# A change to a kernel

A Trainium2 kernel in raw Bass for eight cores. Each change is traced through the code before it is run; then its result is given, and at the end why.

## The inputs

From the reference program:

~~~python
kernel_name = 'mk_adaln_ffn_d2_seqx_r4_e9cbd0'
~~~

The reference program's inputs, by name, type and shape, before any split over the cores:

~~~text
x: float32 [64, 64, 1024]
cond_128: float32 [64, 128]
fside_S_0: float32 [64]
L0_cond_W0: float32 [128, 128]
L0_cond_b0: float32 [128]
L0_cond_W1: float32 [128, 128]
L0_cond_b1: float32 [128]
L0_cond_W2: float32 [128, 8]
L0_cond_b2: float32 [8]
L0_cond_weight: float32 [8, 64, 64, 1]
L0_cond_bias_k: float32 [8, 64]
L0_ffn_A: float32 [64, 16, 1024]
L0_ffn_B: float32 [64, 1024, 16]
L0_ffn_Wr: float32 [64, 1024]
L1_cond_weight: float32 [64, 16, 9]
L1_cond_c_weight: float32 [64, 128]
L1_ffn_qw: int32 [1024, 1024]
L1_ffn_sw: float32 []
L1_ffn_bias: float32 [1024]
~~~

## The kernel

This version passes the check below. Parts that the changes do not touch are left out, as marked.

~~~python
import numpy as np
import concourse.bass as bass
from concourse import mybir
from contextlib import ExitStack
NCORES = 8
def adaln_ffn_core(nc, x, xa, mlp, rowvec, mixk, wr, a1, an, b, q, conv_taps, sw, bias, out):
    f32, f32r, bf16, i32 = mybir.dt.float32, mybir.dt.float32r, mybir.dt.bfloat16, mybir.dt.int32
    ALU, ACT, AX = mybir.AluOpType, mybir.ActivationFunctionType, mybir.AxisListType
    P = 128
    T, _, L = x.shape
    NG, CG = 4, 16
    C = NG * CG
    BT = P // C
    NB = BT * T
    NK = rowvec.shape[1] - C - P - T
    ROWS = T * P
    E = HID = P
    LC = L // P
    KX = wr.shape[1] // LC
    JC = an.shape[0]
    R = JC * P // KX
    D = NO = L
    HALF = 512
    KH = JC // 2
    SCALING = 32.0 / R
    LOWEST = -3.4028234663852886e38
    PH = P // CG
    M = L // PH
    PAD = 4
    NQ = 2
    OG = C // NG
# ... lines 32 to 34 left out
    WK = 0
    CW = WK + C * NK
    OWN = CW + C
    DIAG = OWN + BT
    BIAS_K = DIAG + NK
    BIAS_OWN = BIAS_K + P
    MIXK = BIAS_OWN + NK
    with ExitStack() as ctx:
        base = -(-nc.sbuf_base // 64) * 64
        SIZE = {f32: 4, f32r: 4, i32: 4, bf16: 2}
        free = [base]
        def sb(name, shape, dt=f32, at=free):
            size = SIZE[dt]
            for n in shape[1:]:
                size *= n
            here = at[0]
            at[0] += -(-size // 32) * 32
            return nc.alloc_sbuf_tensor_at(name, shape, dt, offset=here)
        xb_at = [free[0]]
        xb = sb("xb", [P, T, L])
        xb_end = free[0]
        NRAW = 4
        raw_at = [free[0]]
        raw = [sb(f"raw{i}", [P, L]) for i in range(NRAW)]
        xt_at = [free[0]]
        hg_hi = sb("hg_hi", [P, JC, ROWS], f32r)
        hg_lo = sb("hg_lo", [P, JC, ROWS], f32r)
        xt_end = free[0]
        late_at = [free[0]]
# ... lines 64 to 72 left out
        slots4_at = [free[0]]
        x1_ph = sb("x1_ph", [P, PH, M])
        x1_ph_end = free[0]
        b_hi = sb("b_hi", [P, JC, D], f32r)
        b_hi_end = free[0]
        b_lo = sb("b_lo", [P, JC, D], bf16)
        b_lo_end = free[0]
        NLATE = 3
# ... lines 81 to 85 left out
        runs_at = [free[0]]
        runs = sb("runs", [P, BT * NG, M + 1])
        bias_bc = sb("bias_bc", [P, NO])
        g_t = sb("g_t", [P, ROWS])
        ctx_bc = sb("ctx_bc", [P, ROWS])
        agg_b = sb("agg_b", [P, T, P])
        rs_t = sb("rs_t", [P, JC])
        sw_bc = sb("sw_bc", [P, 1])
        ident = sb("ident", [P, P])
        assert free[0] <= nc.sbuf_usable_end
        x_hi = sb("x_hi", [P, LC, ROWS], f32r, xt_at)
        x_lo = sb("x_lo", [P, LC, ROWS], f32r, xt_at)
        assert xt_at[0] <= xt_end
        slots_at, slots2_at = [b_hi_end - JC * D * 4], [b_lo_end - JC * D * 2]
        slots = (raw + [sb(f"slot{i}", [P, L], f32, slots_at) for i in range(JC - NLATE)]
                 + [sb(f"slot{i}", [P, L], f32, slots2_at) for i in range(JC - NLATE, JC - NLATE + 2)]
                 + [sb(f"slot{i}", [P, L], f32, slots3_at) for i in range(JC - NLATE + 2, JC - NLATE + 4)]
                 + [sb(f"slot{JC - NLATE + 4}", [P, L], f32, slots4_at)])
        assert slots3_at[0] <= taps_end and slots4_at[0] <= x1_ph_end
# ... lines 105 to 107 left out
        runs_lo = sb("runs_lo", [P, BT * NG, M + 1], bf16, late_at)
        z = sb("z", [P, PH, P], f32, late_at)
        z_hi = [sb("z_hi0", [P, PH, P], f32r, late_at), sb("z_hi1", [P, PH, P], f32r, raw_at)]
        z_lo = [sb("z_lo0", [P, PH, P], f32r, late_at), sb("z_lo1", [P, PH, P], f32r, raw_at)]
        taps_raw = sb("taps_raw", [P, NQ, NG, P], f32, runs_at)
        assert late_at[0] <= late_end
        wr_parts = sb("wr_parts", [P, LC, 2 * KX], f32r, xb_at)
        wr_raw = sb("wr_raw", [P, LC, KX], f32, xb_at)
        bias_terms = sb("bias_terms", [P, T, P], f32, xb_at)
        bias_lo_at = [xb_at[0]]
        bias_lo = sb("bias_lo", [P, T, P], f32r, bias_lo_at)
        sc_t = sb("sc_t", [P, ROWS], f32, xb_at)
        agg_w = sb("agg_w", [P, T, P], f32, xb_at)
        prod = sb("prod", [P, 2, C, NK], f32, xb_at)
        assert xb_at[0] <= xb_end
        bias_hi = sb("bias_hi", [P, T, P], f32r, stage_at)
        ones_r = sb("ones_r", [P, P], f32r, stage_at)
        assert stage_at[0] <= stage_end
        mlp_sb = sb("mlp_sb", [P, NB + 2 * HID + 2 + NK], f32, early_at)
        mixk_sb = sb("mixk_sb", [P, MIXK], f32, early_at)
        rowvec_sb = sb("rowvec_sb", [NB, NK + C + P + T], f32, early_at)
        h_mlp = sb("h_mlp", [HID, 2, NB], f32, early_at)
        ones = sb("ones", [P, P], f32, early_at)
# ... lines 131 to 157 left out
        ctx_rows = nc.dram_tensor("ctx_rows", [NB, C], f32, kind="Internal").ap()
        x1_phases = nc.dram_tensor("x1_phases", [T, PH, P, M], f32, kind="Internal").ap()
        ps = ctx.enter_context(nc.psum_tensor("ps", [P, 8, HALF], f32))
        P0 = (0, 1, 2, 3)
        SC_T, SMALL, AGG_B = 4, 5, 7
        MLP, LOGITS, ATT, CTX = 0, 2 * NB, 2 * NB + NK, 2 * NB + (1 + T) * NK
        P1 = (6, 7, 0, 4)
        SC, RSW, G_T = 0, T * KX, 1
        MIX = ((2, 3, 4, 5), (6, 7, 0, 1), (6, 7, 0, 1), (6, 7, 0, 1))
        X1 = (2, 3)
        Z = (4, 6)
        Y = (0, 1)
        def sem(name):
            return ctx.enter_context(nc.semaphore(name))
        mlp_in, rowvec_in, mixk_in = sem("mlp_in"), sem("rowvec_in"), sem("mixk_in")
        x_in = [sem(f"x_in{t}") for t in range(T)]
        wr_in, taps_in, bias_in = sem("wr_in"), sem("taps_in"), sem("bias_in")
        raw_in = [sem(f"raw_in{i}") for i in range(len(slots))]
        zeroed, consts, filler_sb = sem("zeroed"), sem("consts"), sem("filler_sb")
# ... lines 177 to 182 left out
        mix_step, agg_w_sb, agg_hi_sb, agg_lo_sb = sem("mix_step"), sem("agg_w_sb"), sem("agg_hi_sb"), sem("agg_lo_sb")
        ones_r_sb, bias_hi_sb, bias_lo_sb = sem("ones_r_sb"), sem("bias_hi_sb"), sem("bias_lo_sb")
        bias_terms_sb, agg_b_ps, agg_b_sb = sem("bias_terms_sb"), sem("agg_b_ps"), sem("agg_b_sb")
        ctx_ps, ctx_sb, ctx_out, ctx_in = sem("ctx_ps"), sem("ctx_sb"), sem("ctx_out"), sem("ctx_in")
        b_own_step = sem("b_own_step")
        wr_hi_sb, wr_lo_sb, rsw_sb, rs_sb = sem("wr_hi_sb"), sem("wr_lo_sb"), sem("rsw_sb"), sem("rs_sb")
# ... lines 189 to 195 left out
        hg_hi_sb, hg_lo_sb = sem("hg_hi_sb"), sem("hg_lo_sb")
        x1_ps, x1_ph_sb, x1_sb, x1_bias = sem("x1_ps"), sem("x1_ph_sb"), sem("x1_sb"), sem("x1_bias")
        x1_phases_in = [sem(f"x1_phases_in{t}") for t in range(T)]
        runs_in = [sem(f"runs_in{t}") for t in range(T)]
# ... lines 200 to 203 left out
        LOADS = [(("xa", 0), 4), (("xa", 1), 5), (("xa", 2), 6), (("xa", 3), 7), (("xa", 4), 8), (("xa", 5), 9),
# ... lines 205 to 210 left out
        ORDER = [load for load, _ in LOADS]
        SLOT = dict(LOADS)
        SOURCE = {"xa": xa, "a1": a1, "an": an, "b": b, "q": q}
        def users(which, n):
            place = ORDER.index((which, n))
            return [load for load in ORDER[:place] if SLOT[load] == SLOT[which, n]]
        def raw_of(which, n):
            return slots[SLOT[which, n]]
        def raw_arrived(which, n):
            return raw_in[SLOT[which, n]], 16 * (len(users(which, n)) + 1)
        def upper(plane):
            return plane.bitcast(bf16).rearrange("p (n two) -> p n two", two=2)[:, :, 1]
        def a_lo_of(c):
            return a_lo[:, c, :]
        def a1_raw(c):
            return raw_of("a1", c // 2)[:, c % 2 * HALF:(c % 2 + 1) * HALF]
        def pair(t, half):
            at = MIX[t][2 * half]
            return ps[:, at:at + 2, :].rearrange("p k n -> p (k n)").rearrange("p (c u n) -> p c u n", u=2, n=P)
        block = ctx.enter_context(nc.Block())
        @block.sync
        def _(sp):
            def raw_free(which, n):
                if which == "xa":
                    sp.wait_ge(x_lo_sb, n + 1)
                    sp.wait_ge(a0_lo_sb, n + 1)
                elif which == "a1":
                    sp.wait_ge(a1_lo_sb, 2 * n + 2)
                elif which == "an":
                    sp.wait_ge(rs_sb, n + 1)
                elif which == "b":
                    sp.wait_ge(b_lo_sb, n + 1)
                else:
                    sp.wait_ge(q_sb, n + 1)
            def load(which, n):
                if users(which, n):
                    raw_free(*users(which, n)[-1])
                slot = SLOT[which, n]
                dst = slots[slot][:, :]
                sp.dma_start(dst.bitcast(i32) if which == "q" else dst, SOURCE[which][n, :, :]).then_inc(raw_in[slot], 16)
            load("xa", 0)
            load("xa", 1)
            load("xa", 2)
            sp.dma_start(mixk_sb[:, :], mixk).then_inc(mixk_in, 16)
            load("xa", 3)
            load("xa", 4)
            sp.dma_start(wr_raw[:, :, :].rearrange("p c k -> p (c k)"), wr).then_inc(wr_in, 16)
            for c in range(5, LC):
                load("xa", c)
            for n in range(LC // 2):
                load("a1", n)
# ... lines 262 to 274 left out
            sp.wait_ge(rsw_sb, 1)
            sp.wait_ge(agg_b_ps, 1)
            sp.dma_start(xb[:, 1, :], x[1, :, :]).then_inc(x_in[1], 16)
            sp.wait_ge(sc_ps, 1)
# ... lines 279 to 283 left out
            sp.dma_start(taps_raw[:, :, :, :].rearrange("p q g n -> p (q g n)"), conv_taps).then_inc(taps_in, 16)
            sp.dma_start(sw_bc[:, :], sw.broadcast_to([P, 1])).then_inc(bias_in, 16)
            sp.dma_start(bias_bc[:, :], bias.broadcast_to([P, NO])).then_inc(bias_in, 16)
            sp.dma_start(ctx_bc[:, :], ctx_rows.rearrange("(one b) o -> one (b o)", one=1)
                         .broadcast_to([P, NB * C])).then_inc(ctx_in, 16)
            for n in range(LC):
                load("q", n)
            def to_runs(t):
                sp.wait_ge(x1_ph_sb, 2 * (t + 1))
                sp.dma_start(x1_phases[t].rearrange("h r m -> r h m"), x1_ph[:, :, :]).then_inc(x1_phases_in[t], 16)
                if t == 0:
                    sp.wait_ge(runs_zeroed, 2)
                else:
                    sp.wait_ge(runs_lo_sb, BT * t)
                sp.wait_ge(x1_phases_in[t], 16)
                for lo, m0 in ((0, 1), (PAD, 0)):
                    sp.dma_start(runs[lo * CG:(lo + PAD) * CG, :, m0:m0 + M],
                                 x1_phases[t, PAD - lo:2 * PAD - lo, :, :].rearrange("h (c a) m -> (h c) a m", c=CG)).then_inc(runs_in[t], 16)
            def store(t):
                for h in range(2):
                    sp.wait_ge(y_sb, 2 * t + h + 1)
                    hs = slice(h * HALF, (h + 1) * HALF)
                    sp.dma_start(out[t, :, hs], xb[:, t, hs]).then_inc(y_out, 16)
            for t in range(T):
                to_runs(t)
# ... lines 309 to 312 left out
        def _(pool):
            pool.memset(ident[:, :], 0.0).then_inc(zeroed, 1)
            pool.wait_ge(zeroed, 1)
            pool.affine_select(out=ident[:, :], in_=ident[:, :], compare_op=ALU.not_equal, fill=1.0,
                               base=0, pattern=[[-1, P]], channel_multiplier=1).then_inc(consts, 1)
            pool.memset(ones[:, :], 1.0).then_inc(consts, 1)
            def add_bias(t):
                pool.wait_ge(x1_sb, 2 * (t + 1))
                pool.tensor_tensor(xb[:, t, :], xb[:, t, :], bias_bc[:, :], ALU.add).then_inc(x1_bias, 1)
            pool.wait_ge(mixk_in, 16)
            pool.wait_ge(att_own_sb, 2)
            pool.tensor_tensor(bias_terms[:, :, :], mixk_sb[:, BIAS_K:BIAS_K + P].unsqueeze(1).broadcast_to([P, T, P]),
                               att_own[:, :].unsqueeze(2).broadcast_to([P, T, P]), ALU.mult).then_inc(bias_terms_sb, 1)
            pool.wait_ge(bias_in, 32)
            for t in range(T):
                add_bias(t)
        @block.scalar
        def _(act):
            act.dma_start(mlp_sb[:, :], mlp).then_inc(mlp_in, 16)
            act.dma_start(rowvec_sb[:, :], rowvec).then_inc(rowvec_in, 16)
            act.wait_ge(consts, 1)
            act.activation(warm[:, :], ident[:, 0:1], ACT.Gelu)
            act.wait_ge(mlp_in, 16)
            for n, at in enumerate((B0, B1)):
                act.wait_ge(hid_ps, n + 1)
                act.activation(h_mlp[:, n, :], ps[:, SMALL, MLP + n * NB:MLP + (n + 1) * NB], ACT.Gelu,
                               bias=mlp_sb[:, at:at + 1]).then_inc(hid_sb, 1)
            def xa_lead(c):
                act.wait_ge(*raw_arrived("xa", c))
                act.activation(x_hi[:, c, :], raw_of("xa", c)[:, 0:ROWS], ACT.Copy).then_inc(x_hi_sb, 1)
                if c >= 1:
                    act.activation(a_hi[:, c, :], raw_of("xa", c)[:, ROWS:ROWS + HALF], ACT.Copy).then_inc(a0_hi_sb, 1)
            def a_lead(c):
                if c < LC - 1:
                    act.wait_ge(step_ps, c + 1)
                else:
                    act.wait_ge(p_ps, T)
                act.wait_ge(*raw_arrived("a1", c // 2))
                act.activation(a_hi[:, c, :], a1_raw(c), ACT.Copy).then_inc(a1_hi_sb, 1)
            def row_sum(n):
                act.wait_ge(*raw_arrived("an", n))
                act.activation(raw_of("an", n)[:, :], raw_of("an", n)[:, :], ACT.Copy,
                               accum_out=rs_t[:, n:n + 1]).then_inc(rs_sb, 1)
            def p_lead(half, t):
                act.wait_ge(p_ps, T * half + t + 1)
                act.activation(p_hi[:, t, half * HALF:(half + 1) * HALF], ps[:, (P0, P1)[half][t], :],
                               ACT.Copy).then_inc(p_hi_sb, 1)
            def agg_lead(t):
                act.wait_ge(agg_w_sb, t + 1)
                act.activation(agg_hl[:, t, 0, :], agg_w[:, t, :], ACT.Copy).then_inc(agg_hi_sb, 1)
            def b_lead(n):
                act.wait_ge(*raw_arrived("b", n))
                if n == 0:
                    act.wait_ge(a1_lo_sb, LC)
                elif n <= 4:
                    act.wait_ge(rs_sb, n)
                if n >= JC - NLATE:
                    act.wait_ge(sc_ps, 1)
                act.activation(b_hi[:, n, :], raw_of("b", n)[:, :], ACT.Copy).then_inc(b_hi_sb, 1)
            def q_float(n):
                act.wait_ge(*raw_arrived("q", n))
                act.activation(q_hi[:, n, :], raw_of("q", n)[:, :].bitcast(i32), ACT.Copy).then_inc(q_sb, 1)
            def hg_lead(t, half):
                act.wait_ge(hg_sb, 2 * t + half + 1)
                act.activation(hg_hi[:, half * KH:(half + 1) * KH, t * P:(t + 1) * P], stage[:, half, :, :],
                               ACT.Copy).then_inc(hg_hi_sb, 1)
            def runs_lead(t):
                act.wait_ge(runs_in[t], 32)
                if t >= 1:
                    act.wait_ge(conv_ps, BT * t)
                for bt in range(BT):
                    gs = slice(bt * NG, (bt + 1) * NG)
                    act.activation(runs_hi[:, gs, :], runs[:, gs, :], ACT.Copy).then_inc(runs_hi_sb, 1)
            def z_lead(t):
                act.wait_ge(z_sb, BT * (t + 1))
                if t >= 2:
                    act.wait_ge(y_ps, 2 * (t - 1))
                for h in range(2):
                    hs = slice(h * PH // 2, (h + 1) * PH // 2)
                    act.activation(z_hi[t % 2][:, hs, :], z[:, hs, :], ACT.Copy).then_inc(z_hi_sb, 1)
            xa_lead(0)
            xa_lead(1)
# ... lines 395 to 400 left out
            act.wait_ge(wr_in, 16)
            act.activation(wr_parts[:, :, 0:KX], wr_raw[:, :, :], ACT.Copy).then_inc(wr_hi_sb, 1)
            xa_lead(5)
            xa_lead(6)
            xa_lead(7)
            act.wait_ge(consts, 2)
            act.activation(ones_r[:, :], ones[:, :], ACT.Copy).then_inc(ones_r_sb, 1)
            act.wait_ge(bias_terms_sb, 1)
            act.activation(bias_hi[:, :, :], bias_terms[:, :, :], ACT.Copy).then_inc(bias_hi_sb, 1)
            a_lead(0)
            a_lead(1)
            a_lead(2)
            agg_lead(0)
            a_lead(3)
            a_lead(4)
            agg_lead(1)
            act.wait_ge(agg_b_ps, 1)
            act.activation(agg_b[:, :, :].rearrange("p t n -> p (t n)"), ps[:, AGG_B, :], ACT.Copy).then_inc(agg_b_sb, 1)
            a_lead(5)
            row_sum(0)
            agg_lead(2)
            row_sum(1)
            a_lead(6)
            row_sum(2)
            agg_lead(3)
            act.wait_ge(sc_t_ps, 1)
            act.activation(sc_t[:, :], ps[:, SC_T, :], ACT.Copy).then_inc(sc_t_sb, 1)
            row_sum(3)
            a_lead(7)
            for t in range(T):
                p_lead(0, t)
            b_lead(0)
            row_sum(4)
            row_sum(5)
            p_lead(1, 0)
            row_sum(6)
            act.wait_ge(gate_step, 2)
            act.activation(s_exp, s_exp, ACT.Exp).then_inc(gate_exp, 1)
            row_sum(7)
            b_lead(1)
            b_lead(2)
# ... lines 442 to 446 left out
            act.wait_ge(g_t_ps, 1)
            act.activation(g_t[:, :], ps[:, G_T, :], ACT.Copy).then_inc(g_t_sb, 1)
            b_lead(6)
            hg_lead(0, 0)
            hg_lead(0, 1)
            b_lead(7)
            p_lead(1, 3)
            hg_lead(1, 0)
            hg_lead(1, 1)
            act.wait_ge(b_lo_sb, JC)
            act.wait_ge(taps_in, 16)
            act.activation(taps[:, :, :, 0, :], taps_raw[:, :, :, :], ACT.Copy).then_inc(taps_hi_sb, 1)
            act.wait_ge(p_ps, 2 * T)
            act.wait_ge(h_ps, 8)
            for n in range(LC):
                q_float(n)
            hg_lead(2, 0)
            hg_lead(2, 1)
            hg_lead(3, 0)
            hg_lead(3, 1)
            act.wait_ge(h_ps, 4 * T)
            for t in range(T):
                runs_lead(t)
                z_lead(t)
        @block.vector
        def _(dve):
            dve.memset(filler[:, :], 1.0).then_inc(filler_sb, 1)
            def xa_rest(c):
                dve.wait_ge(x_hi_sb, c + 1)
                dve.tensor_tensor(x_lo[:, c, :], raw_of("xa", c)[:, 0:ROWS], x_hi[:, c, :].bitcast(f32),
                                  ALU.subtract).then_inc(x_lo_sb, 1)
                if c == 0:
                    dve.wait_ge(a0_first_sb, 1)
                else:
                    dve.wait_ge(a0_hi_sb, c)
                dve.tensor_tensor(a_lo_of(c), raw_of("xa", c)[:, ROWS:ROWS + HALF], a_hi[:, c, :].bitcast(f32),
                                  ALU.subtract).then_inc(a0_lo_sb, 1)
            def a_rest(c):
                dve.wait_ge(a1_hi_sb, c + 1)
                dve.tensor_tensor(a_lo_of(c), a1_raw(c), a_hi[:, c, :].bitcast(f32), ALU.subtract).then_inc(a1_lo_sb, 1)
            def mix_terms(t):
                kernels = mixk_sb[:, WK:WK + C * NK].rearrange("p (o k) -> p o k", k=NK)
                dve.tensor_tensor(prod[:, t % 2, :, :], kernels, att[:, t, :].unsqueeze(1).broadcast_to([P, C, NK]),
                                  ALU.mult).then_inc(mix_step, 1)
            def mix_sum(t):
                dve.wait_ge(mix_step, 2 * t + 1)
                dve.tensor_reduce(agg_sum[:, t % 2, :], prod[:, t % 2, :, :], AX.X, ALU.add).then_inc(mix_step, 1)
                dve.wait_ge(mix_step, 2 * t + 2)
                dve.tensor_tensor(agg_w[:, t, :].rearrange("p (c b g) -> p c b g", b=BT, g=NG),
                                  agg_sum[:, t % 2, :].rearrange("p (c g) -> p c g", g=NG).unsqueeze(2).broadcast_to([P, CG, BT, NG]),
                                  mixk_sb[:, OWN:OWN + BT].unsqueeze(1).unsqueeze(3).broadcast_to([P, CG, BT, NG]),
                                  ALU.mult).then_inc(agg_w_sb, 1)
            def agg_rest(t):
                dve.wait_ge(agg_hi_sb, t + 1)
                dve.tensor_tensor(agg_hl[:, t, 1, :], agg_w[:, t, :], agg_hl[:, t, 0, :].bitcast(f32),
                                  ALU.subtract).then_inc(agg_lo_sb, 1)
            def p_rest(half, t):
                ks = slice(half * HALF, (half + 1) * HALF)
                dve.wait_ge(p_hi_sb, T * half + t + 1)
                dve.tensor_tensor(p_lo[:, t, ks], ps[:, (P0, P1)[half][t], :], p_hi[:, t, ks].bitcast(f32),
                                  ALU.subtract).then_inc(p_lo_sb, 1)
            def gated_sum(t):
                for half in range(2):
                    if t >= 1:
                        dve.wait_ge(hg_lo_sb, 2 * (t - 1) + half + 1)
                    dve.wait_ge(h_ps, 4 * t + 2 * half + 2)
                    for c in range(KH):
                        n = half * KH + c
                        last = dve.scalar_tensor_tensor(out=stage[:, half, c, :], in0=agg_b[:, t, :], scalar=rs_t[:, n:n + 1],
                                                        in1=pair(t, half)[:, c, 0, :], op0=ALU.mult, op1=ALU.add)
                    last.then_inc(h_lead, 1)
                for half in range(2):
                    dve.wait_ge(h_lead, 2 * t + half + 1)
                    dve.tensor_tensor(stage[:, half, :, :], pair(t, half)[:, :, 1, :], stage[:, half, :, :],
                                      ALU.add).then_inc(h_sum, 1)
            def gated(t):
                ts = slice(t * P, (t + 1) * P)
                for half in range(2):
                    dve.wait_ge(h_sum, 2 * t + half + 1)
                    dve.tensor_tensor(stage[:, half, :, :], stage[:, half, :, :],
                                      g_t[:, ts].unsqueeze(1).broadcast_to([P, KH, P]), ALU.mult).then_inc(hg_sb, 1)
            def hg_rest(t):
                for half in range(2):
                    cs, ts = slice(half * KH, (half + 1) * KH), slice(t * P, (t + 1) * P)
                    dve.wait_ge(hg_hi_sb, 2 * t + half + 1)
                    dve.tensor_tensor(hg_lo[:, cs, ts], stage[:, half, :, :], hg_hi[:, cs, ts].bitcast(f32),
                                      ALU.subtract).then_inc(hg_lo_sb, 1)
            def b_rest(n):
                dve.wait_ge(b_hi_sb, n + 1)
                if n == JC - NLATE:
                    dve.wait_ge(g_t_ps, 1)
                dve.tensor_tensor(b_lo[:, n, :], raw_of("b", n)[:, :], b_hi[:, n, :].bitcast(f32),
                                  ALU.subtract).then_inc(b_lo_sb, 1)
            def x1_half(t, h):
                xs = xb[:, t, h * HALF:(h + 1) * HALF]
                dve.wait_ge(x1_ps, 2 * t + h + 1)
                dve.wait_ge(x_in[t], 16)
                if t >= 1 and h == 0:
                    dve.wait_ge(x1_phases_in[t - 1], 16)
                dve.scalar_tensor_tensor(out=x1_ph[:, :, h * HALF // PH:(h + 1) * HALF // PH].rearrange("p h m -> p m h"),
                                         in0=ps[:, X1[h], :].rearrange("p (m h) -> p m h", h=PH), scalar=SCALING,
                                         in1=xs.rearrange("p (m h) -> p m h", h=PH),
                                         op0=ALU.mult, op1=ALU.add).then_inc(x1_ph_sb, 1)
                dve.scalar_tensor_tensor(out=xs, in0=ps[:, X1[h], :], scalar=SCALING, in1=xs,
                                         op0=ALU.mult, op1=ALU.add).then_inc(x1_sb, 1)
            def runs_rest(t):
                for bt in range(BT):
                    gs = slice(bt * NG, (bt + 1) * NG)
                    dve.wait_ge(runs_hi_sb, BT * t + bt + 1)
                    dve.tensor_tensor(runs_lo[:, gs, :], runs[:, gs, :], runs_hi[:, gs, :].bitcast(f32),
                                      ALU.subtract).then_inc(runs_lo_sb, 1)
            def z_sum(t):
                for bt in range(BT):
                    n = BT * t + bt
                    parts = ps[:, Z[bt]:Z[bt] + 2, :].rearrange("p k n -> p (k n)").rearrange(
                        "p (g q h o) -> p q g h o", g=NG, q=2, h=PH)
                    zs = z[:, :, :].rearrange("p h (o b g) -> p b g h o", b=BT, g=NG)[:, bt, :, :, :]
                    add = ctx_bc[:, n * C:(n + 1) * C].rearrange("p (g o) -> p g o", g=NG).unsqueeze(2).broadcast_to(
                        [P, NG, PH, OG])
                    dve.wait_ge(conv_ps, n + 1)
                    if t >= 1 and bt == 0:
# ... lines 568 to 571 left out
            def z_rest(t):
                for h in range(2):
                    hs = slice(h * PH // 2, (h + 1) * PH // 2)
                    dve.wait_ge(z_hi_sb, 2 * t + h + 1)
                    dve.tensor_tensor(z_lo[t % 2][:, hs, :], z[:, hs, :], z_hi[t % 2][:, hs, :].bitcast(f32),
                                      ALU.subtract).then_inc(z_lo_sb, 1)
            def result(t):
                dve.wait_ge(x1_bias, t + 1)
                for h in range(2):
                    xs = xb[:, t, h * HALF:(h + 1) * HALF]
                    dve.wait_ge(y_ps, 2 * t + h + 1)
                    dve.scalar_tensor_tensor(out=xs, in0=ps[:, Y[h], :], scalar=sw_bc[:, 0:1], in1=xs,
                                             op0=ALU.mult, op1=ALU.add).then_inc(y_sb, 1)
            dve.wait_ge(*raw_arrived("xa", 0))
            dve.tensor_copy(a_hi[:, 0, :], raw_of("xa", 0)[:, ROWS:ROWS + HALF]).then_inc(a0_first_sb, 1)
            xa_rest(0)
            dve.wait_ge(rowvec_in, 16)
            dve.wait_ge(logits_ps, 1)
            dve.tensor_tensor(l_exp[:, :], ps[0:NB, SMALL, LOGITS:LOGITS + NK], rowvec_sb[:, B2:B2 + NK], ALU.add).then_inc(soft, 1)
            dve.wait_ge(soft, 1)
            dve.tensor_reduce(l_max[:, :], l_exp[:, :], AX.X, ALU.max).then_inc(soft, 1)
# ... lines 593 to 621 left out
            dve.wait_ge(ctx_ps, 1)
            dve.tensor_tensor(ctx_own[:, :], ps[0:NB, SMALL, CTX:CTX + C], rowvec_sb[:, FSIDE:FSIDE + C], ALU.add).then_inc(ctx_sb, 1)
            xa_rest(6)
            mix_terms(0)
            xa_rest(7)
            mix_sum(0)
            mix_terms(1)
            dve.wait_ge(bias_hi_sb, 1)
            dve.tensor_tensor(bias_lo[:, :, :], bias_terms[:, :, :], bias_hi[:, :, :].bitcast(f32), ALU.subtract).then_inc(bias_lo_sb, 1)
            a_rest(0)
            a_rest(1)
# ... lines 633 to 693 left out
            p_rest(1, 1)
            dve.wait_ge(agg_b_sb, 1)
            dve.wait_ge(rs_sb, JC)
            gated_sum(0)
            b_rest(2)
            b_rest(3)
            p_rest(1, 2)
            dve.wait_ge(g_t_sb, 1)
            gated(0)
            hg_rest(0)
            b_rest(4)
            b_rest(5)
            p_rest(1, 3)
            b_rest(6)
            b_rest(7)
            gated_sum(1)
            gated(1)
            hg_rest(1)
            dve.wait_ge(taps_hi_sb, 1)
            dve.tensor_tensor(taps[:, :, :, 1, :], taps_raw[:, :, :, :], taps[:, :, :, 0, :].bitcast(f32),
                              ALU.subtract).then_inc(taps_lo_sb, 1)
            dve.wait_ge(taps_lo_sb, 1)
            dve.memset(runs[0:PAD * CG, :, 0:1], 0.0).then_inc(runs_zeroed, 1)
            dve.memset(runs[PAD * CG:P, :, M:M + 1], 0.0).then_inc(runs_zeroed, 1)
            dve.wait_ge(bias_in, 32)
            dve.wait_ge(ctx_in, 16)
            x1_half(0, 0)
            x1_half(0, 1)
            gated_sum(2)
            gated(2)
            hg_rest(2)
            x1_half(1, 0)
            x1_half(1, 1)
            gated_sum(3)
            gated(3)
            hg_rest(3)
            runs_rest(0)
            x1_half(2, 0)
            x1_half(2, 1)
            z_sum(0)
            z_rest(0)
            runs_rest(1)
            x1_half(3, 0)
            x1_half(3, 1)
            z_sum(1)
            z_rest(1)
# ... lines 740 to 750 left out
        def _(pe):
            def keep_clock(n):
                for _ in range(n):
                    pe.matmul(ps[:, P1[0], :], filler[:, 0:P], filler[:, :], start=True, stop=True)
            def hidden_part(bank, c, t, part, first, final):
                w, v = (x_hi, x_lo, x_hi)[part], (a_hi[:, c, :], upper(a_hi[:, c, :]), a_lo_of(c))[part]
                w = w[:, c, t * P:(t + 1) * P]
                if part >= 1:
                    w = upper(w)
                return pe.matmul(ps[:, bank, :], w, v,
                                 start=(first and part == 0), stop=(final and part == 2))
            def step(c):
                for part in range(3):
                    if part == 0:
                        pe.wait_ge(x_hi_sb, c + 1)
                        if c == 0:
                            pe.wait_ge(a0_first_sb, 1)
                        else:
                            pe.wait_ge(a0_hi_sb, c)
                    elif part == 1:
                        pe.wait_ge(x_lo_sb, c + 1)
                    else:
                        pe.wait_ge(a0_lo_sb, c + 1)
                    for t in range(T):
                        last = hidden_part(P0[t], c, t, part, c == 0, c == LC - 1)
                        if c == LC - 1 and part == 2:
                            last.then_inc(p_ps, 1)
                if c < LC - 1:
                    last.then_inc(step_ps, 1)
            def rest_of(t, chunks):
                for c in chunks:
                    if t == 0:
                        pe.wait_ge(a1_lo_sb, c + 1)
                    hidden_part(P1[t], c, t, 0, c == 0, False)
                for c in chunks:
                    hidden_part(P1[t], c, t, 1, False, False)
                    last = hidden_part(P1[t], c, t, 2, False, c == LC - 1)
                if chunks[-1] == LC - 1:
                    last.then_inc(p_ps, 1)
            def scores_t(c):
                for part, v in enumerate((x_hi, x_lo)):
                    last = pe.matmul(ps[:, SC_T, :], wr_parts[:, c, :], v[:, c, :],
                                     start=(c == 0 and part == 0), stop=(c == LC - 1 and part == 1))
                if c == LC - 1:
                    last.then_inc(sc_t_ps, 1)
            def mixed(t):
                for odd in range(2):
                    at = odd * 2 * P
                    for n in range(odd, JC, 2):
                        pe.matmul(ps[:, MIX[t][n // 2], at:at + 2 * P], p_hi[:, t, n * P:(n + 1) * P],
                                  agg_hl[:, t, :, :].rearrange("p u n -> p (u n)"), start=True, stop=False)
                    for n in range(odd, JC, 2):
                        last = pe.matmul(ps[:, MIX[t][n // 2], at:at + P], p_lo[:, t, n * P:(n + 1) * P], upper(agg_hl[:, t, 0, :]),
                                         start=False, stop=True)
                        if odd == 1:
                            last.then_inc(h_ps, 1)
            def project(t):
                ts = slice(t * P, (t + 1) * P)
                def lead(h, c):
                    hs = slice(h * HALF, (h + 1) * HALF)
                    pe.matmul(ps[:, X1[h], :], hg_hi[:, c, ts], b_hi[:, c, hs], start=(c == 0), stop=False)
                def rest(h, c):
                    hs = slice(h * HALF, (h + 1) * HALF)
                    pe.matmul(ps[:, X1[h], :], upper(hg_lo[:, c, ts]), upper(b_hi[:, c, hs]), start=False, stop=False)
                    return pe.matmul(ps[:, X1[h], :], upper(hg_hi[:, c, ts]), b_lo[:, c, hs], start=False, stop=(c == JC - 1))
                for h in range(2):
                    if t >= 1:
                        pe.wait_ge(x1_sb, 2 * (t - 1) + h + 1)
                    for c in range(JC):
                        if h == 0 and c % KH == 0:
                            pe.wait_ge(hg_hi_sb, 2 * t + c // KH + 1)
                        if h == 0 and t == 0:
                            pe.wait_ge(b_hi_sb, c + 1)
                        lead(h, c)
                    if t >= 1:
                        if h == 0:
                            pe.wait_ge(hg_lo_sb, 2 * t + 2)
                        for c in range(JC):
                            last = rest(h, c)
                        last.then_inc(x1_ps, 1)
                if t == 0:
                    pe.wait_ge(hg_lo_sb, 2)
                    for h in range(2):
                        for c in range(JC):
                            if h == 0:
                                pe.wait_ge(b_lo_sb, c + 1)
                            last = rest(h, c)
                        last.then_inc(x1_ps, 1)
            def convolve(t):
                for bt in range(BT):
                    pe.wait_ge(runs_lo_sb, BT * t + bt + 1)
                    if t >= 1:
                        pe.wait_ge(z_sb, BT * (t - 1) + bt + 1)
                    def lead(g, s):
                        at = g % 2 * 2 * P
                        return pe.matmul(ps[:, Z[bt] + g // 2, at:at + 2 * P], runs_hi[:, bt * NG + g, s:s + M],
                                         taps[:, s, g, :, :].rearrange("p u n -> p (u n)"), start=(s == 0), stop=(s == NQ - 1))
                    def rest(g, s):
                        at = g % 2 * 2 * P
                        pe.matmul(ps[:, Z[bt] + g // 2, at:at + P], runs_lo[:, bt * NG + g, s:s + M], upper(taps[:, s, g, 0, :]),
                                  start=False, stop=False)
                    for pair_of in ((0, 2), (1, 3)):
                        for g in pair_of:
                            lead(g, 0)
                        for g in pair_of:
                            for s in range(NQ):
                                rest(g, s)
                        for g in pair_of:
                            last = lead(g, 1)
                    last.then_inc(conv_ps, 1)
            def quantized(t):
                for h in range(2):
                    hs = slice(h * HALF, (h + 1) * HALF)
                    if t >= 1:
                        pe.wait_ge(y_sb, 2 * (t - 1) + h + 1)
                    for c in range(LC):
                        if h == 0 and c % (LC // 2) == 0:
                            pe.wait_ge(z_hi_sb, 2 * t + c // (LC // 2) + 1)
                        pe.matmul(ps[:, Y[h], :], z_hi[t % 2][:, c, :], q_hi[:, c, hs], start=(c == 0), stop=False)
                    for c in range(LC):
                        if h == 0 and c % (LC // 2) == 0:
                            pe.wait_ge(z_lo_sb, 2 * t + c // (LC // 2) + 1)
                        last = pe.matmul(ps[:, Y[h], :], upper(z_lo[t % 2][:, c, :]), upper(q_hi[:, c, hs]),
                                         start=False, stop=(c == LC - 1))
                    last.then_inc(y_ps, 1)
            pe.wait_ge(filler_sb, 1)
            keep_clock(5)
            pe.wait_ge(mlp_in, 16)
            pe.matmul(ps[:, SMALL, MLP:MLP + NB], mlp_sb[:, W0:W0 + HID], mlp_sb[:, EMB:EMB + NB], start=True, stop=True).then_inc(hid_ps, 1)
            pe.wait_ge(hid_sb, 1)
            pe.matmul(ps[:, SMALL, MLP + NB:MLP + 2 * NB], mlp_sb[:, W1:W1 + HID], h_mlp[:, 0, :], start=True, stop=True).then_inc(hid_ps, 1)
            keep_clock(2)
            pe.wait_ge(hid_sb, 2)
            pe.matmul(ps[0:NB, SMALL, LOGITS:LOGITS + NK], h_mlp[:, 1, :], mlp_sb[:, W2:W2 + NK], start=True, stop=True).then_inc(logits_ps, 1)
            keep_clock(3)
            step(0)
            step(1)
            step(2)
            step(3)
            pe.wait_ge(mixk_in, 16)
            pe.matmul(ps[0:NB, SMALL, CTX:CTX + C], mlp_sb[:, EMB:EMB + NB], mixk_sb[:, CW:CW + C], start=True, stop=True).then_inc(ctx_ps, 1)
            pe.wait_ge(rowvec_in, 16)
            pe.wait_ge(l_of_sb, 1)
            pe.matmul(ps[:, SMALL, ATT:ATT + T * NK], rowvec_sb[:, SEL:SEL + P], l_of[:, :, :].rearrange("p t k -> p (t k)"),
                      start=True, stop=True).then_inc(att_ps, 1)
            step(4)
            step(5)
            pe.wait_ge(ones_r_sb, 1)
            pe.wait_ge(bias_hi_sb, 1)
            pe.matmul(ps[:, AGG_B, :], ones_r[:, :], bias_hi[:, :, :].rearrange("p t n -> p (t n)"), start=True, stop=False)
            pe.wait_ge(bias_lo_sb, 1)
            pe.matmul(ps[:, AGG_B, :], ones_r[:, :], bias_lo[:, :, :].rearrange("p t n -> p (t n)"),
                      start=False, stop=True).then_inc(agg_b_ps, 1)
            pe.wait_ge(wr_lo_sb, 1)
            for c in range(4):
                scores_t(c)
            step(6)
            for c in range(4, LC):
                pe.wait_ge(x_lo_sb, c + 1)
                scores_t(c)
            step(7)
            pe.wait_ge(consts, 1)
            pe.wait_ge(sc_t_sb, 1)
            for t in range(T):
                last = pe.transpose(ps[:, SC_T, t * P:(t + 1) * P], sc_t[:, t * P:(t + 1) * P], ident[:, :])
            last.then_inc(s_pre_ps, 1)
            rest_of(0, range(0, LC // 2))
            pe.wait_ge(hid_sb, 2)
            pe.wait_ge(att_sb, 1)
            pe.wait_ge(ctx_sb, 1)
            pe.wait_ge(rsw_sb, 1)
            pe.wait_ge(s_pre_sb, 1)
            pe.wait_ge(agg_w_sb, T)
            pe.matmul(ps[:, SMALL, RSW:RSW + KX], ones[:, :], rsw[:, :], start=True, stop=True)
            for t in range(T):
                at = SC + t * KX
                last = pe.matmul(ps[:, SMALL, at:at + KX], agg_w[:, t, :], s_pre[:, t, :], start=True, stop=True)
            last.then_inc(sc_ps, 1)
            rest_of(0, range(LC // 2, LC))
            rest_of(1, range(LC))
            pe.wait_ge(agg_lo_sb, T)
            pe.wait_ge(p_lo_sb, T + 1)
            pe.wait_ge(gate_step, 1)
            mixed(0)
            rest_of(2, range(LC))
            pe.wait_ge(gates_sb, 1 + P // KX)
            for t in range(T):
                last = pe.transpose(ps[:, G_T, t * P:(t + 1) * P], gates[:, t, :, :].rearrange("p u k -> p (u k)"), ident[:, :])
            last.then_inc(g_t_ps, 1)
# ... lines 940 to 946 left out
            pe.wait_ge(h_sum, 4)
            pe.wait_ge(p_lo_sb, 2 * T)
            mixed(2)
            project(1)
            pe.wait_ge(h_sum, 6)
            mixed(3)
            project(2)
            pe.wait_ge(taps_lo_sb, 1)
            pe.wait_ge(h_sum, 8)
            convolve(0)
            project(3)
            convolve(1)
            pe.wait_ge(q_sb, LC)
            quantized(0)
            convolve(2)
            quantized(1)
            convolve(3)
            quantized(2)
            quantized(3)
def kernel(x, cond_128, fside_S_0, L0_cond_W0, L0_cond_b0, L0_cond_W1, L0_cond_b1, L0_cond_W2, L0_cond_b2,
# ... lines 967 to 970 left out
    P = 128
    x = np.asarray(x)
    batches, C, L = x.shape
    NB = batches // NCORES
    T = NB * C // P
    LC = L // P
    cond = np.asarray(cond_128)
    A, B, Wr, q = np.asarray(L0_ffn_A), np.asarray(L0_ffn_B), np.asarray(L0_ffn_Wr), np.asarray(L1_ffn_qw)
    KX, R, D = A.shape
    JC = KX * R // P
    NK = L0_cond_bias_k.shape[0]
    HALF = JC * P // 2
# ... lines 983 to 987 left out
    PH = L // P
    qt = q.reshape(q.shape[0], P, PH).transpose(2, 1, 0)
    w = np.asarray(L1_cond_weight)
    CO, CG, TAPS = w.shape
    NG, BT = C // CG, P // C
# ... lines 993 to 1012 left out
    rowvec = np.concatenate([np.tile(np.asarray(L0_cond_b2), (NB, 1)), np.tile(np.asarray(fside_S_0), (NB, 1)),
# ... lines 1014 to 1025 left out
        mlp = np.concatenate([cond[mine].T, np.asarray(L0_cond_W0), np.asarray(L0_cond_b0)[:, None],
                              np.asarray(L0_cond_W1), np.asarray(L0_cond_b1)[:, None], np.asarray(L0_cond_W2)], 1)
# ... lines 1028 to 1032 left out
    aps = {name: nc.dram_tensor(name, v.shape, mybir.dt.from_np(v.dtype), kind="ExternalInput").ap()
           for name, v in inputs[0].items()}
    out = nc.dram_tensor("out", (T, P, L), mybir.dt.float32, kind="ExternalOutput").ap()
# ... lines 1036 to 1039 left out
~~~

## The check

Each version is built for the chip and then run in the instruction-level simulator with its race detector on. The run must end, and the outputs must be finite and agree with the reference within bounds. A version can fail by a data race, a semaphore race, a deadlock, NaN or inf, wrong values, a read of memory that it has not written, or a refusal by the build. The simulator fills memory that was never written with NaN and refuses most reads of bytes that still belong to an earlier tile.

## Change 1, to the kernel above

~~~diff
--- before.py
+++ after.py
@@ -164,7 +164,8 @@
         P1 = (6, 7, 0, 4)
         SC, RSW, G_T = 0, T * KX, 1
         MIX = ((2, 3, 4, 5), (6, 7, 0, 1), (6, 7, 0, 1), (6, 7, 0, 1))
-        X1 = (2, 3)
+        X1 = ((2, 3), (4, 5), (2, 3), (2, 3))
+        X1_USER = (None, None, 0, 2)
         Z = (4, 6)
         Y = (0, 1)
         def sem(name):
@@ -248,7 +249,9 @@
                 slot = SLOT[which, n]
                 dst = slots[slot][:, :]
                 sp.dma_start(dst.bitcast(i32) if which == "q" else dst, SOURCE[which][n, :, :]).then_inc(raw_in[slot], 16)
+            sp.dma_start(mlp_sb[:, :], mlp).then_inc(mlp_in, 16)
             load("xa", 0)
+            sp.dma_start(rowvec_sb[:, :], rowvec).then_inc(rowvec_in, 16)
             load("xa", 1)
             load("xa", 2)
             sp.dma_start(mixk_sb[:, :], mixk).then_inc(mixk_in, 16)
@@ -328,8 +331,6 @@
                 add_bias(t)
         @block.scalar
         def _(act):
-            act.dma_start(mlp_sb[:, :], mlp).then_inc(mlp_in, 16)
-            act.dma_start(rowvec_sb[:, :], rowvec).then_inc(rowvec_in, 16)
             act.wait_ge(consts, 1)
             act.activation(warm[:, :], ident[:, 0:1], ACT.Gelu)
             act.wait_ge(mlp_in, 16)
@@ -414,8 +415,6 @@
             a_lead(3)
             a_lead(4)
             agg_lead(1)
-            act.wait_ge(agg_b_ps, 1)
-            act.activation(agg_b[:, :, :].rearrange("p t n -> p (t n)"), ps[:, AGG_B, :], ACT.Copy).then_inc(agg_b_sb, 1)
             a_lead(5)
             row_sum(0)
             agg_lead(2)
@@ -429,6 +428,8 @@
             a_lead(7)
             for t in range(T):
                 p_lead(0, t)
+            act.wait_ge(agg_b_ps, 1)
+            act.activation(agg_b[:, :, :].rearrange("p t n -> p (t n)"), ps[:, AGG_B, :], ACT.Copy).then_inc(agg_b_sb, 1)
             b_lead(0)
             row_sum(4)
             row_sum(5)
@@ -458,10 +459,12 @@
             act.activation(taps[:, :, :, 0, :], taps_raw[:, :, :, :], ACT.Copy).then_inc(taps_hi_sb, 1)
             act.wait_ge(p_ps, 2 * T)
             act.wait_ge(h_ps, 8)
-            for n in range(LC):
+            for n in range(4):
                 q_float(n)
             hg_lead(2, 0)
             hg_lead(2, 1)
+            for n in range(4, LC):
+                q_float(n)
             hg_lead(3, 0)
             hg_lead(3, 1)
             act.wait_ge(h_ps, 4 * T)
@@ -544,10 +547,10 @@
                 if t >= 1 and h == 0:
                     dve.wait_ge(x1_phases_in[t - 1], 16)
                 dve.scalar_tensor_tensor(out=x1_ph[:, :, h * HALF // PH:(h + 1) * HALF // PH].rearrange("p h m -> p m h"),
-                                         in0=ps[:, X1[h], :].rearrange("p (m h) -> p m h", h=PH), scalar=SCALING,
+                                         in0=ps[:, X1[t][h], :].rearrange("p (m h) -> p m h", h=PH), scalar=SCALING,
                                          in1=xs.rearrange("p (m h) -> p m h", h=PH),
                                          op0=ALU.mult, op1=ALU.add).then_inc(x1_ph_sb, 1)
-                dve.scalar_tensor_tensor(out=xs, in0=ps[:, X1[h], :], scalar=SCALING, in1=xs,
+                dve.scalar_tensor_tensor(out=xs, in0=ps[:, X1[t][h], :], scalar=SCALING, in1=xs,
                                          op0=ALU.mult, op1=ALU.add).then_inc(x1_sb, 1)
             def runs_rest(t):
                 for bt in range(BT):
@@ -709,18 +712,18 @@
             gated_sum(1)
             gated(1)
             hg_rest(1)
+            dve.wait_ge(bias_in, 32)
+            dve.wait_ge(ctx_in, 16)
+            x1_half(0, 0)
+            x1_half(0, 1)
+            gated_sum(2)
+            gated(2)
             dve.wait_ge(taps_hi_sb, 1)
             dve.tensor_tensor(taps[:, :, :, 1, :], taps_raw[:, :, :, :], taps[:, :, :, 0, :].bitcast(f32),
                               ALU.subtract).then_inc(taps_lo_sb, 1)
             dve.wait_ge(taps_lo_sb, 1)
             dve.memset(runs[0:PAD * CG, :, 0:1], 0.0).then_inc(runs_zeroed, 1)
             dve.memset(runs[PAD * CG:P, :, M:M + 1], 0.0).then_inc(runs_zeroed, 1)
-            dve.wait_ge(bias_in, 32)
-            dve.wait_ge(ctx_in, 16)
-            x1_half(0, 0)
-            x1_half(0, 1)
-            gated_sum(2)
-            gated(2)
             hg_rest(2)
             x1_half(1, 0)
             x1_half(1, 1)
@@ -808,14 +811,14 @@
                 ts = slice(t * P, (t + 1) * P)
                 def lead(h, c):
                     hs = slice(h * HALF, (h + 1) * HALF)
-                    pe.matmul(ps[:, X1[h], :], hg_hi[:, c, ts], b_hi[:, c, hs], start=(c == 0), stop=False)
+                    pe.matmul(ps[:, X1[t][h], :], hg_hi[:, c, ts], b_hi[:, c, hs], start=(c == 0), stop=False)
                 def rest(h, c):
                     hs = slice(h * HALF, (h + 1) * HALF)
-                    pe.matmul(ps[:, X1[h], :], upper(hg_lo[:, c, ts]), upper(b_hi[:, c, hs]), start=False, stop=False)
-                    return pe.matmul(ps[:, X1[h], :], upper(hg_hi[:, c, ts]), b_lo[:, c, hs], start=False, stop=(c == JC - 1))
+                    pe.matmul(ps[:, X1[t][h], :], upper(hg_lo[:, c, ts]), upper(b_hi[:, c, hs]), start=False, stop=False)
+                    return pe.matmul(ps[:, X1[t][h], :], upper(hg_hi[:, c, ts]), b_lo[:, c, hs], start=False, stop=(c == JC - 1))
                 for h in range(2):
-                    if t >= 1:
-                        pe.wait_ge(x1_sb, 2 * (t - 1) + h + 1)
+                    if t >= 2:
+                        pe.wait_ge(x1_sb, 2 * X1_USER[t] + h + 1)
                     for c in range(JC):
                         if h == 0 and c % KH == 0:
                             pe.wait_ge(hg_hi_sb, 2 * t + c // KH + 1)
@@ -877,12 +880,13 @@
             keep_clock(5)
             pe.wait_ge(mlp_in, 16)
             pe.matmul(ps[:, SMALL, MLP:MLP + NB], mlp_sb[:, W0:W0 + HID], mlp_sb[:, EMB:EMB + NB], start=True, stop=True).then_inc(hid_ps, 1)
+            keep_clock(1)
             pe.wait_ge(hid_sb, 1)
             pe.matmul(ps[:, SMALL, MLP + NB:MLP + 2 * NB], mlp_sb[:, W1:W1 + HID], h_mlp[:, 0, :], start=True, stop=True).then_inc(hid_ps, 1)
             keep_clock(2)
             pe.wait_ge(hid_sb, 2)
             pe.matmul(ps[0:NB, SMALL, LOGITS:LOGITS + NK], h_mlp[:, 1, :], mlp_sb[:, W2:W2 + NK], start=True, stop=True).then_inc(logits_ps, 1)
-            keep_clock(3)
+            keep_clock(4)
             step(0)
             step(1)
             step(2)
@@ -895,12 +899,6 @@
                       start=True, stop=True).then_inc(att_ps, 1)
             step(4)
             step(5)
-            pe.wait_ge(ones_r_sb, 1)
-            pe.wait_ge(bias_hi_sb, 1)
-            pe.matmul(ps[:, AGG_B, :], ones_r[:, :], bias_hi[:, :, :].rearrange("p t n -> p (t n)"), start=True, stop=False)
-            pe.wait_ge(bias_lo_sb, 1)
-            pe.matmul(ps[:, AGG_B, :], ones_r[:, :], bias_lo[:, :, :].rearrange("p t n -> p (t n)"),
-                      start=False, stop=True).then_inc(agg_b_ps, 1)
             pe.wait_ge(wr_lo_sb, 1)
             for c in range(4):
                 scores_t(c)
@@ -914,6 +912,12 @@
             for t in range(T):
                 last = pe.transpose(ps[:, SC_T, t * P:(t + 1) * P], sc_t[:, t * P:(t + 1) * P], ident[:, :])
             last.then_inc(s_pre_ps, 1)
+            pe.wait_ge(ones_r_sb, 1)
+            pe.wait_ge(bias_hi_sb, 1)
+            pe.matmul(ps[:, AGG_B, :], ones_r[:, :], bias_hi[:, :, :].rearrange("p t n -> p (t n)"), start=True, stop=False)
+            pe.wait_ge(bias_lo_sb, 1)
+            pe.matmul(ps[:, AGG_B, :], ones_r[:, :], bias_lo[:, :, :].rearrange("p t n -> p (t n)"),
+                      start=False, stop=True).then_inc(agg_b_ps, 1)
             rest_of(0, range(0, LC // 2))
             pe.wait_ge(hid_sb, 2)
             pe.wait_ge(att_sb, 1)
@@ -927,6 +931,7 @@
                 last = pe.matmul(ps[:, SMALL, at:at + KX], agg_w[:, t, :], s_pre[:, t, :], start=True, stop=True)
             last.then_inc(sc_ps, 1)
             rest_of(0, range(LC // 2, LC))
+            pe.wait_ge(agg_b_sb, 1)
             rest_of(1, range(LC))
             pe.wait_ge(agg_lo_sb, T)
             pe.wait_ge(p_lo_sb, T + 1)
@@ -953,6 +958,7 @@
             project(2)
             pe.wait_ge(taps_lo_sb, 1)
             pe.wait_ge(h_sum, 8)
+            pe.wait_ge(x1_sb, 4)
             convolve(0)
             project(3)
             convolve(1)
~~~

### Trace

1. Hunks in order.
- `X1` becomes four bank pairs, (2,3), (4,5), (2,3), (2,3), and `X1_USER` is new.
- The `mlp` and `rowvec` DMAs move from the scalar queue to SP, around `load("xa", 0)`. Semaphores `mlp_in` and `rowvec_in`.
- The ACT copy of bank 7 into `agg_b` moves from after `agg_lead(1)` to after `p_lead(0, 3)`.
- `q_float` is split 4 + 4 around `hg_lead(2, *)`.
- `x1_half` reads `X1[t][h]`.
- On DVE, `x1_half(0, *)`, `gated_sum(2)` and `gated(2)` now precede the taps remainder and the `runs` memsets.
- `project` writes `X1[t][h]`, and waits on `x1_sb` only for t >= 2.
- `keep_clock(1)` is added and 3 becomes 4. Bank 6.
- The two AGG_B matmuls (`ones_r`, `bias_hi`, `bias_lo`, bank 7) move from after `step(5)` to after the `sc_t` transposes.
- New PE waits: `agg_b_sb` 1 before `rest_of(1)`, and `x1_sb` 4 before `convolve(0)`.

2. Are banks 4 and 5 free when `project(1)` writes them without a wait? Earlier users are SC_T (4), SMALL (5), MIX[0] (2..5) and P1[3] (4). Before `mixed(2)` PE waits `h_sum` 4, so `gated_sum(0)`, which gives the first two counts, has read 4 and 5. It also waits `p_lo_sb` 8, so `p_rest(1, 3)` and the `p_lead(1, 3)` before it have read bank 4. `mixed(2)` writes 6, 7, 0, 1. Closed for `project(1)`.

3. `project(2)` writes 2 and 3: `2 * X1_USER[2] + h + 1` gives 1 and 2, the counts of `x1_half(0, 0)` and `(0, 1)`. `project(3)`: 5 and 6, the counts of `x1_half(2, *)`. `convolve(0)` writes Z banks 4,5 then 6,7. `pe.wait_ge(x1_sb, 4)` covers `x1_half(1, *)` on 4,5, and `h_sum` 8 covers `gated_sum(3)` on 6,7. Bank use there is ordered.

4. Can the new DVE order stall? `x1_half(0, *)` needs `x1_ps` 1 and 2 from `project(0)`, which needs `hg_lo_sb` 2 and `b_lo_sb` 8; both are earlier on DVE. `bias_in` and `ctx_in` come from SP DMAs issued before the q loads. `gated_sum(2)` needs `h_ps` 10 and 12 from `mixed(2)`, which asks `h_sum` 4, already met by `gated_sum(1)`. `taps_hi_sb` comes from ACT after `b_lo_sb` 8. ACT then stops at `hg_lead(2, 0)` for `hg_sb` 5, from `gated(2)`, which now precedes the taps wait. No cycle.

5. SP's `to_runs(0)` waits `runs_zeroed` 2, which arrives later. Before `x1_half(1, 0)` DVE waits `x1_phases_in[0]` 16, and that DMA precedes the `runs_zeroed` wait on SP. The `q` loads that precede it could hold SP; each waits on earlier users, and `q_float(4..7)` waits for its own loads and for `hg_sb` 6 through `hg_lead(2, 1)`. The `hg_sb` count is met by `gated(2)`, before any dependence on SP's phase DMAs. No cycle.

6. `x1_ph` shares bytes with the last slot. `x1_half(0)` now no longer sits behind `taps_hi_sb`. It still waits for `x1_ps` 1, which `project(0)` raises after `b_lo_sb` 8, and stands behind `wait_ge(rs_sb, JC)`, so the b and an readers are done. A `q` in that slot would be read after ACT's taps copy in either order. The `LOADS` rows are partly left out, and nothing rests on them here.

7. The mlp and rowvec DMAs: one increment of 16 each, on their own semaphores, into their own tensors, with HWDGE on SP. PE waits `mlp_in` before reading and DVE waits `rowvec_in`. Legal and covered. The added `keep_clock` calls write bank 6 before `rest_of(0)` starts it with `start`; no reader of bank 6 exists that early.

8. Bank 7: the AGG_B matmuls come before `rest_of(1)`, which writes P1[1] = 7. `pe.wait_ge(agg_b_sb, 1)` holds PE until ACT has copied bank 7. ACT reaches that copy after `p_lead(0, *)`, which needs `p_ps` 4 from `step(7)`, earlier on PE. `gated_sum(0)` still waits `agg_b_sb`. SP waits `agg_b_ps` and directly afterwards `sc_ps`, which already needed `sc_t_sb`; the delayed increment adds no cycle there.

9. The AGG_B operands now live longer. `bias_hi` and `ones_r` lie at `stage_at`. The first printed writer of `stage` is `gated_sum(0)`, behind `agg_b_sb`. Held.

10. And `bias_lo`? `bias_lo_at = [xb_at[0]]` is a copied list, so allocating `bias_lo` does not advance `xb_at`. The next line, `sc_t = sb("sc_t", [P, ROWS], f32, xb_at)`, starts at the same byte. Sizes: `bias_lo` is 4 * 128 * 4 = 2048 bytes; `sc_t` is 512 * 4 = 2048 bytes. The two are the same bytes. With KX = 64 for the `2 * KX` rows (128 partitions of `ps[:, SC_T, :]` are copied), the offset in `xb` is 4096 + 2048 + 2048 = 8192.

11. Who writes there before the moved read? DVE writes `bias_lo` before `a_rest(0)`, giving `bias_lo_sb` 1. ACT writes `sc_t[:, :]` after `act.wait_ge(sc_t_ps, 1)`. `sc_t_ps` is raised by `scores_t(7)`, before `step(7)` on PE. In the old order the AGG_B matmuls stood before `scores_t(0)`, so `sc_t_ps` proved `bias_lo` consumed. That proof has gone with the move.

12. New order on PE: `scores_t(7)`, `step(7)`, `pe.wait_ge(sc_t_sb, 1)`, four transposes of `sc_t`, then the matmul with `ones_r` and `bias_lo`. The wait `bias_lo_sb` 1 has long been met, yet the bytes now hold `sc_t`. This happens on every schedule, because `sc_t_sb` 1 is raised only by the overwriting copy.

13. Would it be a race instead? The ACT write is ordered before the PE read by `sc_t_sb`. The DVE write of `bias_lo` is ordered before the ACT write: ACT has passed `agg_lead(3)`, that is `agg_w_sb` 4. The last of those counts comes from a later DVE instruction, and the VectorE queue is strict FIFO (PSUM page of the Trainium skill). The next writer for these bytes is the load into x[2]'s range of `xb`, behind SP's `sc_ps` wait, and PE raises `sc_ps` after the matmul. All accesses are ordered; only the content is wrong. The bytes are written and finite, so no NaN and no unwritten read.

14. Size of the effect: bank 7 should receive the column sums of the small rounding rest of `bias_terms`. It receives the sums over 128 partitions of the transposed scores instead. `agg_b` then enters every `gated_sum` as `rs_t * agg_b`, and so x1 and all outputs. That is an error of score size, not of rounding size. The second matmul's operands keep their shape and f32r dtype, so nothing in the build changes for it.

15. Weighing: the PSUM moves and the DVE reordering close by their waits. The certain fault is the read of `bias_lo` after `sc_t` has replaced it, ordered and finite. The forecast is a run that ends with values that differ from the reference.

Verdict before the run: it gives wrong values (chance of passing: 4 in 100).

### Result

The version read memory that it had not written, or went out of bounds.

~~~text
RuntimeError: Attempt to read data for sbuf tensor bias_lo_98 (id: 55) accessed memory that's potentially conflicting with
  - sc_t_99 (line 52, 
~~~

## Trying a fix

Steps 10 to 12 found it: `bias_lo_98` (id 55) is read after `sc_t_99` has taken its bytes; the message is cut after "line 52,". `bias_lo` needs bytes that stay its own until the moved matmul. Those of `agg_b` suit: their copy waits for `agg_b_ps`.

~~~diff
--- before.py
+++ after.py
@@ -89,4 +89,5 @@
         g_t = sb("g_t", [P, ROWS])
         ctx_bc = sb("ctx_bc", [P, ROWS])
+        bias_lo_at = [free[0]]
         agg_b = sb("agg_b", [P, T, P])
         rs_t = sb("rs_t", [P, JC])
@@ -115,5 +116,4 @@
         wr_raw = sb("wr_raw", [P, LC, KX], f32, xb_at)
         bias_terms = sb("bias_terms", [P, T, P], f32, xb_at)
-        bias_lo_at = [xb_at[0]]
         bias_lo = sb("bias_lo", [P, T, P], f32r, bias_lo_at)
         sc_t = sb("sc_t", [P, ROWS], f32, xb_at)
~~~

`bias_lo` and `agg_b` are both 2048 bytes per partition, so no total grows. DVE's write reaches PE through `bias_lo_sb`, and ACT's overwrite follows the matmul through `agg_b_ps`; no wait is added. `sc_t` then no longer touches live data. The remaining risks are an unprinted tensor over the bytes of `agg_b`, an unprinted use of `bias_lo_at`, or another fault of the reordering that the early stop hid. A pass is likely. Chance of passing: 88 in 100.

The patched version passed the check.

The run confirms that `bias_lo` over the bytes of `agg_b` passes the check; the patched version was not run on a chip. The patch cures the fault: the matmul again reads DVE's data, and all reorderings of the change stay. It adds no wait. The price is shared bytes: nothing may write `agg_b` before `agg_b_ps`, a wait that its copy out of bank 7 needs in any case. Both hunks were tested together.

## Why change 1 failed

The deciding rule is stated with the check: the simulator refuses most reads of bytes that still belong to an earlier tile. Here the bytes had gone to `sc_t`, which wrote them last, and the read went by the name `bias_lo`. Such a read is refused even when it is ordered and the bytes are finite.

Before the change `sc_t_ps` protected these lines: the AGG_B matmuls stood ahead of `scores_t(7)`, which raises it. A chip would be harmed too: by the code's order the matmul would add column sums of `sc_t` to bank 7, and `agg_b` would be wrong (not run).

The trace in hindsight. Steps 10 to 12 reached the cause. The wrong step is 13: "The bytes are written and finite, so no NaN and no unwritten read." It assumed that only never-written memory is refused, although the check's own text names a second refusal. Two names on one address, with `sc_t` written last, showed that before the run.

Step 15 and the verdict inherit the error. Step 14 describes the arithmetic a chip would do, but the simulator stops at the read before any comparison.

Step 6 left one point loose: "A `q` in that slot would be read after ACT's taps copy in either order" does not show that no such load is live when `x1_ph` is written. The patched version keeps that order and passed, so no second fault showed there.

To carry over. When a matmul is moved past a semaphore wait, list every tensor that shares bytes with its operands and check that each later write of those bytes still waits for the matmul. If such a write, under another name, is now ordered before the matmul, a chip would use the wrong data and this simulator refuses the read, before values are compared. If nothing orders the two, it is a race.
